# A change to a kernel

A Trainium2 kernel in raw Bass. Each change is traced through the code before it is run; then its result is given, and at the end why.

## The inputs

From the reference program:

~~~python
kernel_name = 'mk_lm_tower_d1_tok_ids1024_r4_69df43'
~~~

The reference program's inputs, by name, type and shape:

~~~text
x: int32 [32, 512]
L0_tok_W: float32 [256, 50257]
L0_attn_Win_f: float32 [1024, 256]
L0_attn_convw_f: float32 [512, 4]
L0_attn_convb_f: float32 [512]
L0_attn_Wx_f: float32 [80, 512]
L0_attn_Wdt_f: float32 [512, 16]
L0_attn_bdt_f: float32 [512]
L0_attn_Alog_f: float32 [512, 32]
L0_attn_Dp_f: float32 [512]
L0_attn_Wout_f: float32 [256, 512]
L0_attn_ln_g_f: float32 [256]
L0_attn_ln_b_f: float32 [256]
L0_attn_Win_b: float32 [1024, 256]
L0_attn_convw_b: float32 [512, 4]
L0_attn_convb_b: float32 [512]
L0_attn_Wx_b: float32 [80, 512]
L0_attn_Wdt_b: float32 [512, 16]
L0_attn_bdt_b: float32 [512]
L0_attn_Alog_b: float32 [512, 32]
L0_attn_Dp_b: float32 [512]
L0_attn_Wout_b: float32 [256, 512]
L0_attn_ln_g_b: float32 [256]
L0_attn_ln_b_b: float32 [256]
L0_attn_Wfuse: float32 [256, 512]
L0_attn_bfuse: float32 [256]
L0_ffn_ln1_weight: float32 [256]
L0_ffn_ln1_bias: float32 [256]
L0_ffn_ln2_weight: float32 [256]
L0_ffn_ln2_bias: float32 [256]
L0_ffn_qkv_weight: float32 [384, 256]
L0_ffn_proj_weight: float32 [256, 256]
L0_ffn_router_weight: float32 [256, 8]
L0_ffn_moe_w1: float32 [8, 256, 512]
L0_ffn_moe_w2: float32 [8, 512, 256]
~~~

## The kernel

This version passes the check below. Parts that the changes do not touch are left out, as marked.

~~~python
import numpy as np
from collections import namedtuple
from contextlib import ExitStack
import concourse.bass as bass
from concourse import mybir
F32 = mybir.dt.float32
F32R = mybir.dt.float32r
BF16 = mybir.dt.bfloat16
I32 = mybir.dt.int32
U32 = mybir.dt.uint32
ALU = mybir.AluOpType
ACT = mybir.ActivationFunctionType
AX_X = mybir.AxisListType.X
P = 128
DM = 256
# ... lines 16 to 25 left out
SEQ = 512
NSEQ = 32
TT = SEQ // P
PAD = TAPS - 1
EPS = 1e-5
DIRS = 2
# ... lines 32 to 35 left out
def mamba_stage(nc, tok_ids, table, w, h1_dram):
    ctx = ExitStack()
    with ctx:
        def sb(name, shape, dt=F32):
            return ctx.enter_context(nc.sbuf_tensor(name, shape, dt))
# ... lines 41 to 60 left out
        cvec = sb("cvec", [P, DM])
# ... lines 62 to 65 left out
        smask0 = sb("smask0", [NS, P])
        ids = sb("ids", [P, (NSEQ + 2) * TT], I32)
        idc = sb("idc", [P, TT], I32)
        g = sb("g", [P, TT, DM])
        stats = sb("stats", [P, TT, 6])
        mv = sb("mv", [P, TT, 2])
        rstd = sb("rstd", [P, TT])
        nmean = sb("nmean", [P, TT])
# ... lines 74 to 80 stand in the diff
        xd = [sb(f"xd{d}", [P, SEQ]) for d in range(DIRS)]
        bcp = sb("bcp", [NS, SEQ])
        bb = [sb(f"bb{d}", [P, 2, SEQ]) for d in range(DIRS)]
        v = sb("v", [P, MD, SEQ])
        y = sb("y", [P, MD, SEQ])
        lg = sb("lg", [P, MD, SEQ])
        wk = sb("wk", [P, MD, SEQ])
        yz = sb("yz", [P, MD, SEQ])
# ... lines 89 to 96 left out
        dgt = sb("dgt", [P, MD])
        dct = sb("dct", [P, 1])
        dall = sb("dall", [P, 1])
        live = sb("live", [P, DIRS], I32)
        eh = sq[:, 0, :]
        pj = [ctx.enter_context(nc.psum_tensor(f"pj{i}", [P, SEQ], F32)) for i in range(MD)]
        px = ctx.enter_context(nc.psum_tensor("px", [P, SEQ], F32))
        pss = ctx.enter_context(nc.psum_tensor("pss", [P, SEQ], F32))
# ... lines 105 to 111 stand in the diff
        S = {n: sem("m_" + n) for n in names}
        block = ctx.enter_context(nc.Block())
        def wait_apart(eng, semaphore, value):
            value = value if isinstance(value, int) else eng.to_reg(value)
            eng.wait_ge(S["c_tab"], 1)
            eng.wait_ge(semaphore, value)
        def last_tap(m):
            return 6 * (m // 2) + 5 + m % 2
# ... lines 120 to 123 left out
        def weights(eng, d):
# ... lines 125 to 134 left out
            for dst, name in ((convb, "convb"), (bdt, "bdt"), (dp, "Dp"), (lng, "ln_g")):
                eng.dma_start(dst[d][:], k[name]).then_inc(done, 16)
# ... lines 137 to 141 left out
        @block.sync
        def _(sp):
            sp.dma_start(ids[:], tok_ids).then_inc(S["ld_ids"], 16)
            weights(sp, 0)
            def broadcast(t, d):
                if not (isinstance(t, int) and t < 2):
                    wait_apart(sp, S["hc_ok"], t - 1)
                wait_apart(sp, S["xd_ok"], t + 1)
# ... lines 150 to 159 stand in the diff
                with sp.If(go > 0):
                    with sp.Fori(1, NS) as n:
                        c = sp.snap(sp_count)
                        if not (isinstance(t, int) and t == 0):
                            sp.wait_ge(S["hc_ok"], t)
                        wait_apart(sp, S["e_y"], c * MD + 1)
                        for i in range(2):
                            row = bc_dram[d][bass.ds(n + NS * i, 1), :].squeeze(0)
                            sp.dma_start(bb[1 - d][:, i, :], row.partition_broadcast(P)).then_inc(S["e_bc"], 16)
                        sp.reg_add(sp_count, sp_count, 1)
                    wait_apart(sp, S["e_y"], sp.snap(sp_count) * MD + 1)
                with sp.Else():
# ... lines 172 to 178 stand in the diff
                    t = 2 * s + d
# ... lines 180 to 194 stand in the diff
            pool.memset(ones[:], 1.0).then_inc(S["c_tab"], 1)
            pool.wait_ge(S["c_tab"], 1)
            pool.memset(eps[:], EPS).then_inc(S["c_tab"], 1)
            pool.wait_ge(S["c_tab"], 2)
            pool.memset(neg_half[:], -0.5).then_inc(S["c_tab"], 1)
            pool.wait_ge(S["c_tab"], 3)
            pool.memset(ident[:], 0.0).then_inc(S["c_tab"], 1)
            pool.wait_ge(S["c_tab"], 4)
            pool.affine_select(out=ident[:], in_=ident[:], compare_op=ALU.not_equal, fill=1.0, base=0,
                               pattern=[[-1, P]], channel_multiplier=1).then_inc(S["c_tab"], 1)
            pool.wait_ge(S["c_tab"], 5)
            pool.affine_select(out=smask0[:], in_=ones[0:NS, :], compare_op=ALU.is_gt, fill=0.0, base=0,
                               pattern=[[0, P]], channel_multiplier=1).then_inc(S["c_tab"], 1)
            pool.wait_ge(S["c_tab"], 6)
            pool.wait_ge(S["ld_ids"], 16)
            def gather(s):
# ... lines 211 to 217 stand in the diff
                    pool.indirect_dma_start(out=g[:, j, :], out_offset=None, in_=table,
                                            in_offset=bass.IndirectOffsetOnAxis(ap=idc[:, j:j + 1].bitcast(U32), axis=0)
                                            ).then_inc(S["gath"], 16)
            def ln_scale(s):
                wait_apart(pool, S["st_ok"], s + 1)
                if not (isinstance(s, int) and s == 0):
                    wait_apart(pool, S["xn_ok"], TT * s)
                pool.tensor_scalar(r4[:], mv[:, :, 1], 1.0, EPS, ALU.mult, ALU.add).then_inc(S["lnv_ok"], 1)
                pool.tensor_scalar(nmean[:], mv[:, :, 0], -1.0, 0.0, ALU.mult, ALU.add).then_inc(S["lnv_ok"], 1)
                pool.wait_ge(S["lnv_ok"], 2 * s + 2)
                pool.tensor_tensor(rstd[:], r4[:], neg_half[:], ALU.pow).then_inc(S["lnr_ok"], 1)
                pool.wait_ge(S["lnr_ok"], 2 * s + 1)
                pool.tensor_tensor(shift[:], nmean[:], rstd[:], ALU.mult).then_inc(S["lnr_ok"], 1)
            def row_scale(t):
                pool.wait_ge(S["rv_ok"], t + 1)
# ... lines 233 to 248 stand in the diff
                dst = h1_dram[bass.ds(s * SEQ, SEQ), :].rearrange("(j p) c -> p j c", p=P)
                pool.dma_start(dst, fb[d][:], accum_op=ALU.add).then_inc(S["acc"], 16)
            def scan_inputs(t, d):
                pool.wait_ge(S["dt_ok"], t + 1)
                for m in range(MD):
                    pool.tensor_tensor(wk[:, m, :], v[:, m, :], uc[d][:, m, :], ALU.mult).then_inc(S["dtu_ok"], 1)
                pool.wait_ge(S["bcast"], 16 * (t + 1))
# ... lines 256 to 260 left out
            def add_input(t, d):
                for h in range(NP):
                    mm = slice(2 * h, 2 * h + 2)
                    wait_apart(pool, S["q_ok"], NP * t + h + 1)
                    wait_apart(pool, S["du_ok"], MD * t + 2 * h + 2)
                    pool.wait_ge(S["c_tab"], 1)
                    pool.dma_start(qq[:, mm, :].rearrange("p m n -> p (m n)"),
                                   uc[d][:, mm, :].rearrange("p m n -> p (m n)"), accum_op=ALU.add
# ... lines 269 to 276 stand in the diff
                for d in range(DIRS):
                    t = 2 * s + d
                    add_input(t, d)
# ... lines 280 to 287 stand in the diff
                        row_scale(t - 1)
                    if d == 0:
                        gather(s + 2)
                    scan_inputs(t + 1, 1 - d)
            slots(0, True)
            with pool.Fori(1, NSEQ) as s:
                slots(s, False)
            add_rows(2 * NSEQ - 2, 0, NSEQ - 1)
# ... lines 296 to 301 stand in the diff
            weights(act, 1)
            def scan_weights():
                for d in range(DIRS):
                    act.activation(wdta[d][2 * NS:NX, :], wdt[d][2 * NS:NX, :], ACT.Abs).then_inc(S["prep_a"], 1)
                act.wait_ge(S["prep_v"], 2 * DIRS)
                for d in range(DIRS):
                    act.activation(amat[d][:], amat[d][:], ACT.Exp).then_inc(S["prep_a"], 1)
# ... lines 309 to 312 left out
            def row_var(t):
# ... lines 314 to 316 left out
                act.activation(r2[:], pss[:, 0:TT], ACT.Identity, bias=eps[:], scale=1.0 / DM).then_inc(S["rv_ok"], 1)
            def ln_apply(s):
                act.wait_ge(S["lnr_ok"], 2 * s + 2)
                if not (isinstance(s, int) and s == 0):
                    act.wait_ge(S["xt_ps"], KD * s)
                for j in range(TT):
                    act.activation(xn[:, j, :], g[:, j, :], ACT.Identity, bias=shift[:, j:j + 1],
                                   scale=rstd[:, j:j + 1]).then_inc(S["xn_ok"], 1)
            def xt_copy(s):
                for k in range(KD):
                    act.wait_ge(S["xt_ps"], KD * s + k + 1)
                    act.activation(xt[0][:, k, :], pj[k][:], ACT.Copy).then_inc(S["xt_ok"], 1)
            def last_tap_and_bias(t, d, tiles):
                tap = TAPS - 1
                for m in tiles:
# ... lines 332 to 335 left out
                    act.activation(uc[d][:, m, :], pj[m][:], ACT.Identity, bias=convb[d][:, m:m + 1],
# ... lines 337 to 352 left out
            def v_copy(t, d, tiles):
                for m in tiles:
# ... lines 355 to 358 left out
                    act.activation(v[:, m, :], pj[m][:], ACT.Identity, bias=bdt[d][:, m:m + 1]
# ... lines 360 to 374 left out
            def softplus_sum(t, halves=range(NP)):
                for h in halves:
# ... lines 377 to 381 left out
                    act.activation(wk[:, mm, :], y[:, mm, :], ACT.Identity, bias=1.0).then_inc(S["w_ok"], 1)
# ... lines 383 to 411 left out
            def more_states(t, d):
                wait_apart(act, S["fl_ok"], 3 * t + 3)
                go = act.value_load(live[0:1, d:d + 1], min_val=0, max_val=1)
                with act.If(go > 0):
                    with act.Fori(1, NS) as n:
                        c = act.snap(act_count)
                        for m in range(MD):
                            act.wait_ge(S["e_h"], c * MD + m + 1)
                            act.wait_ge(S["h_ok"], MD * t + m + 1)
                            act.activation(y[:, m, :], v[:, m, :], ACT.Exp, scale=amat[d][:, m, bass.ds(n, 1)]
                                           ).then_inc(S["e_da"], 1)
                        act.reg_add(act_count, act_count, 1)
                    wait_apart(act, S["e_y"], act.snap(act_count) * MD + 1)
                with act.Else():
                    act.nop()
# ... lines 427 to 449 left out
            act.wait_ge(S["c_tab"], 2)
# ... lines 451 to 464 left out
            def slots(s, first):
                for d in range(DIRS):
                    t = 2 * s + d
                    front(t + 1, 1 - d, not (first and d == 0))
                    more_states(t, d)
# ... lines 470 to 486 left out
            with act.Fori(1, NSEQ) as s:
                slots(s, False)
            project_copies(2 * NSEQ - 1, range(KD))
            row_var(2 * NSEQ - 1)
            finish(2 * NSEQ - 1, 1)
        @block.tensor
        def _(pe):
            mm = nc.tensor.matmul
            pe.wait_ge(S["c_tab"], 5)
            def fused_bias():
                weights_in(pe)
                pe.wait_ge(S["rows_ok"], 1)
# ... lines 499 to 503 left out
            def turn_x(s):
                pe.wait_ge(S["xn_ok"], TT * (s + 1))
                for k in range(KD):
# ... lines 507 to 510 left out
                    i.then_inc(S["xt_ps"], 1)
# ... lines 512 to 565 left out
            def row_squares(t, last=False):
                pe.wait_ge(S["sq_ok"], KD * (t + 1))
                if not last:
# ... lines 569 to 616 left out
            pe.wait_ge(S["prep_w"], 1)
# ... lines 618 to 622 left out
            with pe.Fori(1, NSEQ) as s:
                slots(s, False)
            fusion(2 * NSEQ - 1, 1)
            row_squares(2 * NSEQ - 1, True)
        @block.vector
        def _(dve):
            tt, ts, stt = nc.vector.tensor_tensor, nc.vector.tensor_scalar, nc.vector.scalar_tensor_tensor
            dve.wait_ge(S["c_tab"], 6)
# ... lines 631 to 635 left out
            def bias_rows():
# ... lines 637 to 641 left out
                i.then_inc(S["rows_ok"], 1)
                for d in range(DIRS):
                    nc.vector.tensor_reduce(almin[d][:], amat[d][:, :, 1:NS], AX_X, ALU.min).then_inc(S["prep_v"], 1)
                    dve.wait_ge(S["prep_v"], 2 * d + 1)
                    ts(amat[d][:], amat[d][:], ALOG_TOP, None, ALU.min).then_inc(S["prep_v"], 1)
            def out_weights():
                for d in range(DIRS):
                    nc.vector.tensor_reduce(wmean[:, d, :], wout[d][:], AX_X, ALU.add).then_inc(S["prep_v"], 1)
                dve.wait_ge(S["prep_v"], 3 * DIRS)
                ts(wmean[:], wmean[:], 1.0 / DM, None, ALU.mult).then_inc(S["prep_v"], 1)
                dve.wait_ge(S["prep_v"], 3 * DIRS + 1)
                dve.wait_ge(S["ct_ok"], 1)
                nc.vector.tensor_copy(cvec[:], po[0][:, 0:DM]).then_inc(S["prep_v"], 1)
                for d in range(DIRS):
# ... lines 656 to 659 left out
                    tt(alb[d][:], almin[d][:], bdt[d][:], ALU.add)
                    i = ts(alok[d][:], almin[d][:], DEAD_LOG, None, ALU.is_gt)
                i.then_inc(S["prep_w"], 1)
                dve.wait_ge(S["prep_w"], 1)
            def ln_stats(s):
                dve.wait_ge(S["gath"], 16 * TT * (s + 1))
                if not (isinstance(s, int) and s == 0):
                    dve.wait_ge(S["xn_ok"], TT * s)
# ... lines 668 to 673 left out
                i.then_inc(S["st_ok"], 1)
            def xt_low(s):
                for k in range(KD):
                    dve.wait_ge(S["xt_ok"], KD * s + k + 1)
                    tt(xt[1][:, k, :], pj[k][:], xt[0][:, k, :].bitcast(F32), ALU.subtract).then_inc(S["xl_ok"], 1)
            def conv(t, d):
                for pair, n in ((0, 0), (0, 1), (0, 2), (1, 0), (1, 1), (1, 2)):
# ... lines 681 to 683 left out
                    for m in (2 * pair, 2 * pair + 1):
# ... lines 685 to 688 left out
                        stt(uc[d][:, m, to], pj[m][:, of], convw[d][:, m, tap:tap + 1], uc[d][:, m, to],
                            ALU.mult, ALU.add).then_inc(S["cv"], 1)
# ... lines 691 to 705 left out
            def dead_mask(t, d):
                dve.wait_ge(S["cnt_ps"], t + 1)
                nc.vector.tensor_reduce(dct[:], px[:, 8:8 + MD], AX_X, ALU.add).then_inc(S["fl_ok"], 1)
# ... lines 709 to 713 left out
            def over_pair(row):
                return row.unsqueeze(1).to_broadcast([P, 2, SEQ])
# ... lines 716 to 723 left out
            def softplus_end(t):
                dve.wait_ge(S["d0_ok"], NP * (t + 1))
                stt(v[:], v[:], 0.0, wk[:], ALU.max, ALU.add).then_inc(S["dt_ok"], 1)
            def scan(t, d):
                step = slice(None) if d == 0 else slice(None, None, -1)
                for m in range(MD):
                    dve.wait_ge(S["da_ok"], MD * t + m + 1)
                    dve.wait_ge(S["tp_ok"], MD * t + m + 1)
                    nc.vector.tensor_tensor_scan(tp[:, m, step], y[:, m, step], tp[:, m, step], 0.0, ALU.mult, ALU.add
# ... lines 733 to 740 left out
            def outputs(t, d):
                dve.wait_ge(S["h_ok"], MD * (t + 1))
                tt(tp[:], tp[:], bb[d][:, 1, :].unsqueeze(1).to_broadcast([P, MD, SEQ]), ALU.mult
                   ).then_inc(S["hc_ok"], 1)
            def more_states(t, d):
                wait_apart(dve, S["fl_ok"], 3 * t + 3)
                go = dve.value_load(live[0:1, d:d + 1], min_val=0, max_val=1)
                step = slice(None) if d == 0 else slice(None, None, -1)
                with dve.If(go > 0):
                    with dve.Fori(1, NS) as n:
                        c = dve.snap(dve_count)
                        if not (isinstance(t, int) and t == 0):
                            dve.wait_ge(S["ss_ps"], t)
                        dve.wait_ge(S["e_bc"], 32 * c + 32)
                        for m in range(MD):
                            at = MD * c + m + 1
                            dve.wait_ge(S["e_y"], at)
                            tt(eh, wk[:, m, :], bb[1 - d][:, 0, :], ALU.mult).then_inc(S["e_tp"], 1)
                            dve.wait_ge(S["e_tp"], at)
                            dve.wait_ge(S["e_da"], at)
                            nc.vector.tensor_tensor_scan(sq[:, 0, step], y[:, m, step], sq[:, 0, step], 0.0, ALU.mult, ALU.add
                                                         ).then_inc(S["e_h"], 1)
                            dve.wait_ge(S["e_h"], at + 1)
                            tt(eh, eh, bb[1 - d][:, 1, :], ALU.mult).then_inc(S["e_hc"], 1)
                            dve.wait_ge(S["e_hc"], at)
                            dve.wait_ge(S[f"mix{m // 2}"], 16 * (t + 1))
                            tt(qq[:, m, :], qq[:, m, :], eh, ALU.add).then_inc(S["e_y"], 1)
                        dve.reg_add(dve_count, dve_count, 1)
                    wait_apart(dve, S["e_y"], dve.snap(dve_count) * MD + 1)
                with dve.Else():
                    dve.nop()
            def sums(t):
                for h, mm in pairs():
                    dve.wait_ge(S["hc_ok"], t + 1)
                    dve.wait_ge(S[f"mix{h}"], 16 * (t + 1))
                    tt(tp[:, mm, :], tp[:, mm, :], qq[:, mm, :], ALU.add).then_inc(S["yv_ok"], 1)
# ... lines 777 to 800 left out
            def slots(s):
                for d in range(DIRS):
                    t = 2 * s + d
                    conv(t + 1, 1 - d)
                    dead_part(t, d)
                    scan(t, d)
                    if d == 1:
                        ln_stats(s + 2)
# ... lines 809 to 817 stand in the diff
                    dead_mask(t + 1, 1 - d)
                    softplus_end(t + 1)
            slots(0)
            with dve.Fori(1, NSEQ) as s:
                slots(s)
NCH = 32
BB = 16
# ... lines 825 to 833 left out
GD = NG * HD
# ... lines 835 to 838 left out
CORES = 3
GROUP = 32
RANKS = 2 * P
X_ROWS = NSEQ * SEQ + PAIR
# ... lines 843 to 847 left out
NTILE = NSEQ * SEQ // P
FF = 512
MF = FF // P
CAP = -(-NSEQ * SEQ * TOP * 5 // (NE * 4))
HALF = 256
HT = HALF // P
MAX_PAIRS = NSEQ * SEQ // PAIR
# ... lines 855 to 857 left out
def attention_stage(nc, w, h1_dram, out, xd_dram, moe):
    ctx = ExitStack()
    with ctx:
        def sb(name, shape, dt=F32):
            return ctx.enter_context(nc.sbuf_tensor(name, shape, dt))
# ... lines 863 to 869 left out
        ident = moe.ident
# ... lines 871 to 881 left out
        core = [sb(f"a_core{i}", [P, TT, DM]) for i in range(CORES)]
# ... lines 883 to 901 left out
        expert = moe.expert
        seen = sb("a_seen", [P, NE])
        ones = sb("a_ones", [P, P], BF16)
        before = sb("a_before", [P, P], BF16)
# ... lines 906 to 915 left out
        both = sb("a_both", [P, TT, NE], BF16)
# ... lines 917 to 936 left out
        zero = moe.zero
# ... lines 938 to 942 left out
        S = {n: ctx.enter_context(nc.semaphore("a_" + n)) for n in names}
        block = ctx.enter_context(nc.Block())
        def wait_apart(eng, *waits):
            waits = [(s, v if isinstance(v, int) else eng.to_reg(v)) for s, v in waits]
            eng.wait_ge(S["c0"], 1)
            for semaphore, value in waits:
                if not (isinstance(value, int) and value <= 0):
                    eng.wait_ge(semaphore, value)
# ... lines 951 to 953 left out
        h1_v = h1_dram.rearrange("(s b) c -> b s c", s=NSEQ)
        out_v = out[0:NSEQ * SEQ, :].rearrange("(s b) c -> b s c", s=NSEQ)
        @block.sync
        def _(sp):
            for dst, name in ((wq, "wq"), (wr, "wr")):
                src = w[name].rearrange("(k p) j e -> p k j e", p=P) if name == "wq" else \
                    w[name].rearrange("(k p) e -> p k e", p=P)
                sp.dma_start(dst[:], src).then_inc(S["ld_w"], 16)
# ... lines 962 to 964 left out
            def load(c):
                for j in range(TT):
                    sp.dma_start(h1[c % RING][:, j, :], h1_v[bass.ds(c * BB + 4 * j, 4), :, :]
                                 ).then_inc(S[f"ld_h{c % RING}"], 16)
            def results(c):
                for j in range(TT):
                    sp.dma_start(out_v[bass.ds(c * BB + 4 * j, 4), :, :], bs[:, j, :]).then_inc(S["st_b"], 16)
# ... lines 972 to 980 left out
            def expert_weights():
                for dst, name, of in ((moe.w1s, "moe_w1", "(k p) f -> p k f"), (moe.w2s, "moe_w2", "(m p) c -> p m c")):
                    rows = DM if name == "moe_w1" else FF
                    sp.dma_start(dst[0][:], w[name][0:rows, :].rearrange(of, p=P)).then_inc(S["ld_e"], 16)
            def empty_rows():
                sp.wait_ge(S["plan_ok"], 1)
                for e in range(NE):
                    row = sp.value_load(moe.plan[0:1, 1, e:e + 1], min_val=0, max_val=NE * X_ROWS - PAIR)
                    sp.dma_start(xd_dram[bass.ds(row, PAIR), :].rearrange("(p j) c -> p j c", p=P), moe.zero[:]
                                 ).then_inc(S["zst"] if e == 0 else moe.emptied, 16)
            for c in range(RING - 1):
                load(c)
            for c in range(NCH + 1):
# ... lines 994 to 996 left out
                if c == 3:
                    sp.wait_ge(S["tab"], TABLES_R)
                    sp.dma_start(out[NSEQ * SEQ:NSEQ * SEQ + PAIR, :].rearrange("(p j) c -> p j c", p=P),
                                 moe.zero[:, :, 0:DM]).then_inc(S["zst"], 16)
# ... lines 1001 to 1008 left out
        def _(pool):
# ... lines 1010 to 1031 left out
            for n, (tile, of) in enumerate(((kb, cmask[rows, :]), (qt, ident[rows, rows]))):
                pool.tensor_copy(tile[rows].rearrange("p b g t -> p (b g) t"),
                                 of.unsqueeze(1).to_broadcast([S_A, BB * NG, S_A])).then_inc(S["c0"], 1)
# ... lines 1035 to 1058 left out
            def scales1(c):
                wait_apart(pool, (S["st1"], 2 * c + 2), (S["core_ok"], TT * c))
                pool.tensor_scalar(ve[:, 0, :], mv[:, :, 1], 1.0, EPS, ALU.mult, ALU.add).then_inc(S["rq1"], 1)
                pool.tensor_scalar(ve[:, 1, :], mv[:, :, 1], 1.0 + EPS, EPS * EPS, ALU.mult, ALU.add
                                   ).then_inc(S["rq1"], 1)
                pool.wait_ge(S["rq1"], 3 * c + 2)
                pool.tensor_tensor(rs1[:], ve[:], nh[:].unsqueeze(1).to_broadcast([P, 2, TT]), ALU.pow
# ... lines 1066 to 1071 left out
            def scales2(c):
                wait_apart(pool, (S["st2"], 2 * c + 2), (S["x2_ok"], TT * c))
                pool.tensor_scalar(ve2[:], mv2[:, :, 1], 1.0, EPS, ALU.mult, ALU.add).then_inc(S["ve2"], 1)
                pool.wait_ge(S["ve2"], c + 1)
                pool.tensor_tensor(rr2[:], ve2[:], nh[:], ALU.pow).then_inc(S["rr2"], 1)
            def per_row(tile, i):
                return tile[:, 4 * i:4 * i + 4, :].unsqueeze(3).to_broadcast([P, 4, NG, S_A])
# ... lines 1079 to 1083 left out
            def base(c):
# ... lines 1085 to 1087 left out
                pool.tensor_tensor(bs[:], hh[:], h1[c % RING][:], ALU.add).then_inc(S["bs_ok"], 1)
            def send(c, tiles=range(TT)):
                wait_apart(pool, (S["rt"], ROUTES * (c + 1)))
                for j in tiles:
                    for k in range(TOP):
                        pool.indirect_dma_start(out=xd_dram, out_offset=bass.IndirectOffsetOnAxis(
                            ap=idx[:, k, j:j + 1].bitcast(U32), axis=0), in_=xs[c % SENDS][:, j, :], in_offset=None
                            ).then_inc(S["scat"], 16)
            def routing_tables():
# ... lines 1097 to 1124 left out
                pool.iota(zero[:, :, TOKEN], [[1, PAIR // P]], base=NSEQ * SEQ, channel_multiplier=PAIR // P,
# ... lines 1126 to 1150 left out
        def _(act):
            act.wait_ge(S["ld_w"], 16 * 5)
            def lt_copy(c):
                for k in range(KD):
                    act.wait_ge(S["t1_ps"], KD * c + k + 1)
                    act.activation(lt[:, k, :], B[k][:], ACT.Identity, bias=lnb[:, 0, k:k + 1],
# ... lines 1157 to 1169 left out
            def vs_copy(c):
                act.wait_ge(S["qk_ps"], QT * (c + 1))
                after(act, "v_ps", 2 * c)
                each = B[2][GD:P, :].rearrange("p (b s) -> p b s", b=BB).unsqueeze(2)
                act.activation(vs[GD:P], each.to_broadcast([GD, BB, NG, S_A]), ACT.Copy).then_inc(S["qk_ok"], 1)
# ... lines 1175 to 1179 left out
            def pt_copy(c, banks):
                for n in banks:
                    i = BANKS[n]
                    act.wait_ge(S["pt_ps"], 4 * c + n + 1)
                    after(act, "av_ps", 2 * c)
                    act.activation(pt[:, 4 * i:4 * i + 4, :], A[i][:].rearrange("p (b n) -> p b n", b=4), ACT.Copy
                                   ).then_inc(S["pt_ok"], 1)
            def ao_copy(c, half):
                for n in (2 * half, 2 * half + 1):
# ... lines 1189 to 1192 left out
                    for h in range(2):
                        dst = ao[GD * h:GD * (h + 1), :, i * P:(i + 1) * P].rearrange("p q (b s) -> p q b s", b=4)
                        act.activation(dst, src[:, 2 * h:2 * h + 2], ACT.Copy).then_inc(S["ao_ok"], 1)
            def x2t_copy(c):
                for k in range(KD):
                    act.wait_ge(S["t2_ps"], KD * c + k + 1)
                    after(act, "lg_ps", c)
                    act.activation(x2t[:, k, :], A[2 + k][:], ACT.Identity, bias=lnb[:, 1, k:k + 1],
# ... lines 1201 to 1215 left out
            def slot(c):
                exp(c, 0)
                exp(c, 1)
                if not (isinstance(c, int) and c < 2):
                    second_odds(c - 2)
                if c + 1 < NCH:
                    for q in range(NQ):
                        q_copy(c + 1, q)
                if c > 0:
# ... lines 1225 to 1233 stand in the diff
                ao_copy(c, 0)
                ao_copy(c, 1)
                if c + 1 < NCH:
                    k_copy(c + 1, range(2, NG))
                    vs_copy(c + 1)
                if c + 2 < NCH:
                    act.wait_ge(S["qk_ps"], QT * (c + 2))
# ... lines 1241 to 1251 left out
            act.activation(moe.w1[0][0][:], moe.w1s[0][:], ACT.Copy).then_inc(S["hi_ok"], 1)
            act.activation(moe.w2[0][0][:], moe.w2s[0][:], ACT.Copy).then_inc(S["hi_ok"], 1)
            act.wait_ge(S["hi_ok"], 2)
        @block.tensor
        def _(pe):
# ... lines 1257 to 1309 left out
            def products(c, half):
                pe.wait_ge(S["v_ok"], 2 * (c + 1))
                if c + 1 < NCH:
                    pe.wait_ge(S["qk_ok"], QK * (c + 1) + 2 * half + 2)
                pe.wait_ge(S["pt_ok"], 4 * c + 2 * half + 2)
                for b in range(4):
                    for n in range(2):
                        i = BANKS[2 * half + n]
                        o = mm(B[half][GD * n:GD * (n + 1), b * P:(b + 1) * P], vb[:, 4 * i + b, :], pt[:, 4 * i + b, :],
                               start=True, stop=True)
                o.then_inc(S["av_ps"], 1)
# ... lines 1321 to 1328 left out
            def turn2(c, last=False):
                pe.wait_ge(S["x2_ok"], TT * (c + 1))
                if not last:
# ... lines 1332 to 1347 left out
            def turn_logits(c):
                pe.wait_ge(S["lgt_ok"], c + 1)
                after(pe, "lg_ok", c)
                nc.tensor.transpose(B[3][:, 0:P], lgt[:], ident[:]).then_inc(S["lg_ps"], 1)
# ... lines 1352 to 1364 left out
            def slot(c):
# ... lines 1366 to 1369 left out
                if c > 0:
                    turn2(c - 1)
                if c > 1:
                    ranks(c - 2)
                if c + 1 < NCH:
                    qk(c + 1, (2,))
                if c > 0:
# ... lines 1377 to 1387 stand in the diff
                    turn1(c + 2)
            for c in range(NCH):
                slot(c)
            ranks(NCH - 2)
            turn2(NCH - 1, True)
            pe.wait_ge(S["rt"], ROUTES * (NCH - 2) + PICKS + 2)
            router(NCH - 1)
            turn_logits(NCH - 1)
# ... lines 1396 to 1414 left out
        def _(dve):
# ... lines 1416 to 1432 left out
            def v_copy(c):
                for i in range(2):
                    dve.wait_ge(S["v_ps"], 2 * c + i + 1)
                    after(dve, "av_ps", 2 * c)
                    tt(vb[:, 8 * i:8 * i + 8, :], B[V_BANK[i]][:].rearrange("p (b n) -> p b n", b=8),
                       vmask[:].unsqueeze(1).to_broadcast([P, 8, NG * HD]), ALU.mult).then_inc(S["v_ok"], 1)
            def less_max(c, banks):
                for n in banks:
# ... lines 1441 to 1446 left out
                    tt(ss[:, 4 * i:4 * i + 4], each,
                       mx[:, 4 * i:4 * i + 4, :].unsqueeze(3).to_broadcast([P, 4, NG, S_A]), ALU.subtract
                       ).then_inc(S["sub_ok"], 1)
            def sums(c):
                for n, i in enumerate(BANKS):
                    dve.wait_ge(S["ex_ok"], 4 * c + n + 1)
                    nc.vector.tensor_reduce(sm[:, 4 * i:4 * i + 4, :], ss[:, 4 * i:4 * i + 4], AX_X, ALU.add
                                            ).then_inc(S["red"], 1)
                    dve.wait_ge(S["red"], 8 * c + n + 5)
                    nc.vector.reciprocal(rs[:, 4 * i:4 * i + 4, :], sm[:, 4 * i:4 * i + 4, :]).then_inc(S["rc_ok"], 1)
            def add_projection(c):
                dve.wait_ge(S["core_ok"], TT * (c + 1))
                dve.wait_ge(S["root_ok"], 2 * c + 2)
                for n, i in enumerate((1, 0)):
                    dve.wait_ge(S["pr_ps"], 2 * c + n + 1)
                    after(dve, "bs_ok", c)
                    for j in (2 * i, 2 * i + 1):
                        last = stt(hh[:, j, :], core[c % CORES][:, j, :], step[:, c * TT + j:c * TT + j + 1],
                                   A[i][:, (j % 2) * DM:(j % 2 + 1) * DM], ALU.mult, ALU.add)
                    last.then_inc(S["hh_ok"], 1)
# ... lines 1467 to 1482 left out
            def keep_logits(c):
                dve.wait_ge(S["lg_ps"], c + 1)
                if not (isinstance(c, int) and c == 0):
                    dve.wait_ge(S["rt"], ROUTES * (c - 1) + PICKS)
                nc.vector.tensor_copy(lgc[:], B[3][:, 0:P].rearrange("p (j e) -> p j e", j=TT)[:, :, 0:NE]
                                      ).then_inc(S["lg_ok"], 1)
            def per_token(col):
                return col.unsqueeze(2).to_broadcast([P, TT, NE])
            def per_expert(tile):
                return tile[:].unsqueeze(1).to_broadcast([P, TT, NE])
            def pick_experts(c):
# ... lines 1494 to 1496 left out
                for k in range(TOP):
# ... lines 1498 to 1502 left out
                    stt(flag[:], flag[:], float(NE), per_expert(expert), ALU.mult, ALU.add).then_inc(S["rt"], 1)
# ... lines 1504 to 1508 left out
                    if k == 0:
                        stt(rest[:], hot[0][:], MASKED, lgc[:], ALU.mult, ALU.add).then_inc(S["rt"], 1)
                        dve.wait_ge(S["rt"], ROUTES * c + n + 6)
                    n += 6
                tt(both[:], hot[0][:], hot[1][:], ALU.add).then_inc(S["rt"], 1)
                tt(both_all[:, bass.ds(c * TT, TT), :], hot[0][:], hot[1][:], ALU.add).then_inc(S["rt"], 1)
                tt(gap[:], top[:, 1, :], top[:, 0, :], ALU.subtract).then_inc(S["rt"], 1)
            def next_rows(c):
                dve.wait_ge(S["rk_ps"], c + 1)
                tt(row[:], B[3][:, RANKS:RANKS + TT * NE].rearrange("p (j e) -> p j e", j=TT), per_expert(seen), ALU.add
                   ).then_inc(S["rt"], 1)
                dve.wait_ge(S["rt"], ROUTES * c + PICKS + 1)
                tt(seen[:], seen[:], B[3][:, RANKS + TT * NE:RANKS + (TT + 1) * NE], ALU.add).then_inc(S["rt"], 1)
            def place(c):
# ... lines 1523 to 1526 left out
                ts(whole[:], odds[:], 1.0, None, ALU.add).then_inc(S["rt"], 1)
                for k in range(TOP):
                    dve.wait_ge(S["rt"], at + 3 + k)
                    nc.vector.tensor_reduce(dest[:, k, :], hrow[k][:], AX_X, ALU.add).then_inc(S["rt"], 1)
                dve.wait_ge(S["rt"], at + 5)
                nc.vector.reciprocal(first[:], whole[:]).then_inc(S["rt"], 1)
                ts(token[:], token[:], float(BB), None, ALU.add).then_inc(S["rt"], 1)
# ... lines 1534 to 1553 left out
            def slot(c):
                first = isinstance(c, int) and c == 0
                if not first:
                    add_projection(c - 1)
                    stats2(c - 1)
                less_max(c, (0, 1))
                v_copy(c)
                if not first:
                    normalise2(c - 1)
                less_max(c, (2, 3))
                sums(c)
# ... lines 1565 to 1574 stand in the diff
                    normalise(c + 2)
            for c in range(NCH):
                slot(c)
            add_projection(NCH - 1)
            stats2(NCH - 1)
            normalise2(NCH - 1)
            next_rows(NCH - 2)
            place(NCH - 2)
            keep_logits(NCH - 1)
# ... lines 1584 to 1586 left out
            def routing():
                nc.vector.tensor_reduce(total[:], both_all[:].rearrange("p t e -> p e t"), AX_X, ALU.add
# ... lines 1589 to 1594 left out
                tt(over[:], count_of.unsqueeze(2).to_broadcast(shape), steps[:].unsqueeze(1).to_broadcast(shape),
                   ALU.is_gt).then_inc(S["seq"], 1)
                tt(planf[:, 1, :], B[0][0:1, NE:2 * NE], row0[0:1, :], ALU.add).then_inc(S["seq"], 1)
                n += 2
                dve.wait_ge(S["seq"], n)
                nc.vector.tensor_reduce(turns[:], over[:], AX_X, ALU.add).then_inc(S["seq"], 1)
                n += 1
                dve.wait_ge(S["seq"], n)
                ts(planf[:, 0, :], turns[0:1, :], 1.0, None, ALU.add).then_inc(S["seq"], 1)
                n += 1
                dve.wait_ge(S["seq"], n)
                nc.vector.tensor_copy(moe.plan[:], planf[:]).then_inc(S["plan_ok"], 1)
                half = NTILE // 2
                for i in range(2):
                    same_v = A[i][:].rearrange("p (t e) -> p t e", e=NE)
                    for e in range(NE):
                        start = 0.0 if i == 0 else rank[:, half - 1, e:e + 1]
                        out = rank[:, half * i:half * (i + 1), e]
                        nc.vector.tensor_tensor_scan(out, onef[:, 0:half], same_v[:, :, e], start, ALU.mult, ALU.add
# ... lines 1614 to 1616 left out
                for i in range(2):
                    part = A[2 + i][:].rearrange("p (t e) -> p t e", e=NE)
                    rows = rank[:, half * i:half * (i + 1), :]
                    tt(rows, rows, part, ALU.add).then_inc(S["seq"], 1)
                    n += 1
                dve.wait_ge(S["seq"], n)
                tt(rank[:], rank[:], base_of.unsqueeze(1).to_broadcast(block_shape), ALU.add).then_inc(S["seq"], 1)
# ... lines 1624 to 1628 left out
                nc.vector.tensor_reduce(few[:], inside[:].rearrange("p t e -> p e t"), AX_X, ALU.add
                                        ).then_inc(S["few_ok"], 1)
                dve.wait_ge(S["hi_ok"], 1)
                tt(moe.w1[0][1][:], moe.w1s[0][:], moe.w1[0][0][:].bitcast(F32), ALU.subtract).then_inc(S["low_ok"], 1)
                dve.wait_ge(S["kept_ps"], 1)
                ts(moe.kept[:], inside_of, -0.5, None, ALU.add).then_inc(S["seq"], 1)
# ... lines 1635 to 1638 left out
def expert_stage(nc, w1_dram, w2_dram, lnw_dram, xd_dram, out, moe):
    ctx = ExitStack()
    with ctx:
        def sb(name, shape, dt=F32):
            return ctx.enter_context(nc.sbuf_tensor(name, shape, dt))
        plan, expert, kept, ident, zero, emptied, w1s, w2s, w1, w2 = moe
# ... lines 1645 to 1658 left out
        names = """c0 ld_w0 ld_w1 hi_ok w1_ok w2_ok ld_x0 ld_x1 t_ps xf_ok xt_ok split f1_ps af_ok a_ok f2_ps y_ok st0 st1
          slot_ok part_ok share_ok to_ok""".split()
        S = {n: ctx.enter_context(nc.semaphore("e_" + n)) for n in names}
        block = ctx.enter_context(nc.Block())
        def wait_apart(eng, *waits):
            waits = [(S[s], v if isinstance(v, int) else eng.to_reg(v)) for s, v in waits]
            eng.wait_ge(S["c0"], 1)
            for semaphore, value in waits:
                eng.wait_ge(semaphore, value)
        def experts(eng, name, turn, weights=None, weights_ahead=None):
            done = eng.alloc_register(name)
            eng.reg_mov(done, 0)
            with eng.Fori(0, NE // 2) as pair:
                for i in range(2):
                    e = 2 * pair + i
                    turns = eng.value_load(plan[0:1, 0, bass.ds(e, 1)], min_val=1, max_val=MAX_PAIRS)
                    if weights:
                        weights(pair, i, eng.snap(done))
                    with eng.Fori(0, turns) as c:
# ... lines 1678 to 1683 left out
        def _(sp):
# ... lines 1685 to 1687 left out
            def turn(pair, i, c, q):
                for n in range(2):
                    sp.wait_ge(S["t_ps"], 2 * q + n + 1)
                    sp.wait_ge(S["slot_ok"], 2 * q + n + 1)
                    rows = xd_dram[bass.ds((2 * pair + i) * X_ROWS + c * PAIR + n * HALF, HALF), :]
                    sp.dma_start(x[n][:], rows.rearrange("(p j) c -> p j c", p=P)).then_inc(S[f"ld_x{n}"], 16)
            q = experts(sp, "e_sp", turn, all_emptied)
            for n in range(2):
                sp.wait_ge(S["t_ps"], 2 * q + n + 1)
                sp.wait_ge(S["slot_ok"], 2 * q + n + 1)
                sp.dma_start(x[n][:], xd_dram[0:HALF, :].rearrange("(p j) c -> p j c", p=P)
# ... lines 1699 to 1701 left out
        def _(pool):
# ... lines 1703 to 1705 left out
            def load_weights(e, i):
                pool.dma_start(w1s[i][:], w1_dram[bass.ds(e * DM, DM), :].rearrange("(k p) f -> p k f", p=P)
                               ).then_inc(S[f"ld_w{i}"], 16)
                pool.dma_start(w2s[i][:], w2_dram[bass.ds(e * FF, FF), :].rearrange("(m p) c -> p m c", p=P)
# ... lines 1710 to 1718 left out
            def turn(pair, i, c, q):
                for n in range(2):
                    pool.wait_ge(S["y_ok"], HT * (2 * q + n + 3))
                    wait_apart(pool, ("to_ok", 2 * q + n + 1))
                    for j in range(HT):
                        pool.indirect_dma_start(out=out, out_offset=bass.IndirectOffsetOnAxis(
                            ap=to[n][:, j:j + 1].bitcast(U32), axis=0), in_=y[n][:, j, :], in_offset=None,
                            compute_op=ALU.add).then_inc(S[f"st{n}"], 16)
# ... lines 1727 to 1731 left out
        def _(pe):
# ... lines 1733 to 1749 left out
            def first_product(q, i):
                pe.wait_ge(S["xt_ok"], 2 * q + 4)
# ... lines 1752 to 1778 left out
        def _(act):
# ... lines 1780 to 1785 left out
            def move(q, n):
                act.wait_ge(S["t_ps"], 2 * q + n + 3)
                act.wait_ge(S["xt_ok"], 2 * q + n + 1)
                for k in range(KD):
                    o = act.activation(xf[n][:, k, :], pt[n][:, k, :], ACT.Identity, bias=ln[:, 1, k:k + 1],
# ... lines 1791 to 1821 left out
        def _(dve):
            tt, ts, stt = nc.vector.tensor_tensor, nc.vector.tensor_scalar, nc.vector.scalar_tensor_tensor
            dve.nop().then_inc(S["xt_ok"], 2)
# ... lines 1825 to 1829 left out
            def shares(q, n, e):
# ... lines 1831 to 1833 left out
                stt(part[n][:], slot[n][:, :, FIRST - DM], expert[:, bass.ds(e, 1)], slot[n][:, :, AHEAD - DM],
                    ALU.is_equal, ALU.mult).then_inc(S["part_ok"], 1)
                dve.wait_ge(S["part_ok"], 4 * q + 2 * n + 1)
                tt(part[n][:], part[n][:], slot[n][:, :, SECOND - DM], ALU.add).then_inc(S["part_ok"], 1)
                dve.wait_ge(S["part_ok"], 4 * q + 2 * n + 2)
                stt(share[n][:], slot[n][:, :, TOKEN - DM], kept[:, bass.ds(e, 1)], part[n][:], ALU.is_lt, ALU.mult
                    ).then_inc(S["share_ok"], 1)
            def split_x(q, n):
# ... lines 1842 to 1846 left out
                tt(xt[1][:, :, half], xf[n][:], xt[0][:, :, half].bitcast(F32), ALU.subtract).then_inc(S["xt_ok"], 1)
# ... lines 1848 to 1862 left out
                split_x(0, n)
            def turn(pair, i, c, q):
                for m in range(MF):
                    split_a(q, m)
                for n in range(2):
                    shares(q, n, 2 * pair + i)
                    split_x(q + 1, n)
# ... lines 1870 to 1876 stand in the diff
    with ExitStack() as ctx:
        def sb(name, shape, dt=F32):
            return ctx.enter_context(nc.sbuf_tensor(name, shape, dt))
        moe = ExpertTiles(
            plan=sb("plan", [1, 2, NE], I32),
            expert=sb("expert", [P, NE]),
            kept=sb("kept", [P, NE]),
            ident=sb("ident2", [P, P]),
            zero=sb("r_zero", [P, PAIR // P, XW]),
            emptied=ctx.enter_context(nc.semaphore("r_emptied")),
            w1s=[sb(f"e_w1s{i}", [P, KD, FF]) for i in range(2)],
# ... lines 1888 to 1894 stand in the diff
def mamba_layout(i):
    out = {}
    for d, suffix in enumerate("fb"):
        def g(name):
            return i[f"L0_attn_{name}_{suffix}"]
        wx = g("Wx")
        out[f"Win{d}"] = g("Win").T
# ... lines 1902 to 1911 left out
def attention_layout(i):
    f = "L0_ffn_"
    w = i[f + "qkv_weight"].reshape(NG, NQ + 2, HD, DM)
    ln = {n: np.stack([per_chunk(i[f + "ln1_" + n]), per_chunk(i[f + "ln2_" + n])], 1) for n in ("weight", "bias")}
    return dict(
# ... lines 1917 to 1920 left out
        lnb=ln["bias"],
# ... lines 1922 to 1925 left out
def ids_layout(x):
    ids = x.reshape(NSEQ, TT, P).transpose(2, 0, 1).reshape(P, NSEQ * TT)
    return np.concatenate([ids, np.zeros((P, 2 * TT), ids.dtype)], 1)
def kernel(**inputs):
# ... lines 1930 to 1935 left out
    handles = {k: nc.dram_tensor("in_" + k, v.shape, mybir.dt.from_np(v.dtype), kind="ExternalInput").ap()
               for k, v in arrays.items()}
    out = nc.dram_tensor("out", [NSEQ * SEQ + PAIR, DM], F32, kind="ExternalOutput").ap()
    build(nc, handles, out)
    results = _run(nc, [{"in_" + k: v for k, v in arrays.items()}], core_ids=[0]).results
    return np.asarray(results[0]["out"])[:NSEQ * SEQ].reshape(NSEQ, SEQ, DM)
~~~

## The check

Each version is built for the chip and then run in the instruction-level simulator with its race detector on. The run must end, and the outputs must be finite and agree with the reference within bounds. A version can fail by a data race, a semaphore race, a deadlock, NaN or inf, wrong values, a read of memory that it has not written, or a refusal by the build. The simulator fills memory that was never written with NaN and refuses most reads of bytes that still belong to an earlier tile. The race detector takes semaphore waits and drains, with what follows from them, as order. Queue order serves between TensorE's matmuls and transposes, except in the row-tile case below; on another engine it does not order a compute instruction's write after an earlier compute instruction's read, whatever the distance. It also counts as data races, when nothing orders them, two engines on one PSUM bank and 32-partition quadrant, reads included; two matmuls from different row tiles of one tiling mode into one bank and quadrant; and two Pool instructions in which different Q7 cores both read or both write the same 16 partitions, the cores being counted from each operand's start partition. A wait on an engine's compute instruction covers its earlier compute instructions. Most reads of SBUF or PSUM bytes last written under another tensor's name are refused, padding included.

## Change 1, to the kernel above

~~~diff
--- before.py
+++ after.py
@@ -74,7 +74,6 @@
         shift = sb("shift", [P, TT])
         xn = sb("xn", [P, TT, DM])
         xt = [sb(f"xt{h}", [P, KD, SEQ], F32R) for h in range(2)]
-        h0c = sb("h0c", [P, 2, TT, DM])
         fb = [sb(f"fb{i}", [P, TT, DM]) for i in range(2)]
         uc = [sb(f"uc{d}", [P, MD, SEQ]) for d in range(DIRS)]
         zs = [sb(f"zs{d}", [P, MD, SEQ]) for d in range(DIRS)]
@@ -105,7 +104,7 @@
         po = [ctx.enter_context(nc.psum_tensor(f"po{i}", [P, SEQ], F32)) for i in range(KD)]
         bc_dram = [nc.dram_tensor(f"bc{d}", [2 * NS, SEQ], F32).ap() for d in range(DIRS)]
         names = """c_tab cv xl_ok ld_win0 ld_win1 ld_w0 ld_w1 ld_ids prep_a win_ok split
-          rows_ok prep_w prep_v idc_ok gath st_ok lnv_ok lnr_ok xn_ok xt_ps xt_ok h0_ok
+          rows_ok prep_w prep_v idc_ok gath bias st_ok lnv_ok lnr_ok xn_ok xt_ps xt_ok
           u_ps a_ok z_ps z_ok uc_ok xd_ps xd_ok bc_ok bcast xd_st dt_ps v_ok vc_ok y_ok l_ok w_ok g_ok
           d0_ok dt_ok dtu_ok tp_ok da_ok h_ok hc_ok q_ok du_ok mix0 mix1 yv_ok yz_ok xm_ok qd_ps gt_ok ct_ok cnt_ps
           fl_ok s_ps o_ps fo_ok sq_ok ss_ps rv_ok rr_ok f_ps fin_ok h1_st acc gt2 e_bc e_da e_tp e_h e_hc e_y""".split()
@@ -150,10 +149,10 @@
                 sp.dma_start(bc_dram[d], xd[d][0:2 * NS, :]).then_inc(S["xd_st"], 16)
                 sp.wait_ge(S["xd_st"], 16 * (t + 1))
                 sp.dma_start(bb[d][:], bc_dram[d][0:2 * NS:NS, :].partition_broadcast(P)).then_inc(S["bcast"], 16)
-            def store_residual(s):
-                sp.wait_ge(S["h0_ok"], s + 1)
+            def store_rows(s):
+                wait_apart(sp, S["gath"], 16 * TT * (s + 1))
                 dst = h1_dram[bass.ds(s * SEQ, SEQ), :].rearrange("(j p) c -> p j c", p=P)
-                sp.dma_start(dst, h0c[:, bass.ds(s % 2, 1)].squeeze(1)).then_inc(S["h1_st"], 16)
+                sp.dma_start(dst, g[:]).then_inc(S["h1_st"], 16)
             def more_states(t, d):
                 wait_apart(sp, S["fl_ok"], 3 * t + 3)
                 go = sp.value_load(live[0:1, d:d + 1], min_val=0, max_val=1)
@@ -172,7 +171,8 @@
                     sp.nop()
             sp_count = sp.alloc_register("sp_states")
             sp.reg_mov(sp_count, 0)
-            store_residual(0)
+            store_rows(0)
+            store_rows(1)
             broadcast(0, 0)
             def slots(s):
                 for d in range(DIRS):
@@ -180,15 +180,11 @@
                     more_states(t, d)
                     broadcast(t + 1, 1 - d)
                     if d == 1:
-                        store_residual(s + 1)
+                        store_rows(s + 2)
             slots(0)
-            with sp.Fori(1, NSEQ - 1) as s:
+            with sp.Fori(1, NSEQ) as s:
                 slots(s)
-            last = NSEQ - 1
-            for d in range(DIRS):
-                more_states(2 * last + d, d)
-                broadcast(2 * last + d + 1, 1 - d)
-            sp.wait_ge(S["h1_st"], 16 * NSEQ)
+            sp.wait_ge(S["h1_st"], 16 * (NSEQ + 2))
             sp.wait_ge(S["bcast"], 16 * (2 * NSEQ + 1))
         @block.gpsimd
         def _(pool):
@@ -211,7 +207,7 @@
                 if not (isinstance(s, int) and s == 0):
                     pool.wait_ge(S["gath"], 16 * TT * s)
                     pool.wait_ge(S["xn_ok"], TT * s)
-                    pool.wait_ge(S["h0_ok"], s)
+                    pool.wait_ge(S["h1_st"], 16 * s)
                 pool.tensor_copy(idc[:], ids[:, bass.ds(s * TT, TT)]).then_inc(S["idc_ok"], 1)
                 wait_apart(pool, S["idc_ok"], s + 1)
                 for j in range(TT):
@@ -233,16 +229,16 @@
                 if not (isinstance(t, int) and t == 0):
                     pool.wait_ge(S["fin_ok"], TT * t)
                 pool.tensor_tensor(r3[:], r2[:], neg_half[:], ALU.pow).then_inc(S["rr_ok"], 1)
-            def keep_residual(s):
-                if not (isinstance(s, int) and s < 2):
-                    pool.wait_ge(S["h1_st"], 16 * (s - 1))
-                pool.wait_ge(S["prep_v"], 3 * DIRS + 2)
-                pool.wait_ge(S["gath"], 16 * TT * (s + 1))
-                pool.tensor_tensor(h0c[:, bass.ds(s % 2, 1)].squeeze(1), g[:],
-                                   cvec[:].unsqueeze(1).to_broadcast([P, TT, DM]), ALU.add).then_inc(S["h0_ok"], 1)
+            def add_bias(s):
+                wait_apart(pool, S["prep_v"], 3 * DIRS + 2)
+                wait_apart(pool, S["h1_st"], 16 * (s + 1))
+                pool.wait_ge(S["c_tab"], 1)
+                dst = h1_dram[bass.ds(s * SEQ, SEQ), :].rearrange("(j p) c -> p j c", p=P)
+                pool.dma_start(dst, cvec[:].unsqueeze(1).to_broadcast([P, TT, DM]), accum_op=ALU.add
+                               ).then_inc(S["bias"], 16)
             def add_rows(t, d, s):
                 wait_apart(pool, S["fin_ok"], TT * (t + 1))
-                wait_apart(pool, S["h1_st"], 16 * (s + 1))
+                wait_apart(pool, S["bias"], 16 * (s + 1))
                 if not (isinstance(t, int) and t == 0):
                     wait_apart(pool, S["acc"], 16 * t)
                 pool.wait_ge(S["c_tab"], 1)
@@ -269,8 +265,8 @@
                                    ).then_inc(S[f"mix{h}"], 16)
             gather(0)
             ln_scale(0)
-            keep_residual(0)
             gather(1)
+            add_bias(0)
             ln_scale(1)
             scan_inputs(0, 0)
             def slots(s, first):
@@ -280,8 +276,7 @@
                     if not first:
                         add_rows(t - 2, d, s - 1)
                     if d == 0:
-                        pool.wait_ge(S["hc_ok"], t + 1)
-                        keep_residual(s + 1)
+                        add_bias(s + 1)
                     else:
                         ln_scale(s + 2)
                     if not (first and d == 0):
@@ -296,6 +291,7 @@
             row_scale(2 * NSEQ - 1)
             add_rows(2 * NSEQ - 1, 1, NSEQ - 1)
             pool.wait_ge(S["acc"], 16 * DIRS * NSEQ)
+            pool.wait_ge(S["bias"], 16 * (NSEQ + 1))
             pool.wait_ge(S["gath"], 16 * TT * (NSEQ + 2))
         @block.scalar
         def _(act):
@@ -809,9 +805,9 @@
                     bc_product(t + 1, 1 - d)
                     outputs(t, d)
                     more_states(t, d)
-                    sums(t)
                     if d == 0:
                         xt_low(s + 1)
+                    sums(t)
                     gate(t, d)
                     dead_test(t + 1, 1 - d)
                     softplus(t + 1)
@@ -1225,9 +1221,9 @@
                     x2t_copy(c - 1)
                 exp(c, 2)
                 exp(c, 3)
+                pt_copy(c, (0, 1))
                 if c > 0:
                     turned_logits(c - 1)
-                pt_copy(c, (0, 1))
                 if c + 1 < NCH:
                     k_copy(c + 1, range(2))
                 pt_copy(c, (2, 3))
@@ -1377,11 +1373,11 @@
                     router(c - 1)
                 turn_p(c, 0)
                 turn_p(c, 1)
-                if c > 0:
-                    turn_logits(c - 1)
                 products(c, 0)
                 turn_p(c, 2)
                 turn_p(c, 3)
+                if c > 0:
+                    turn_logits(c - 1)
                 products(c, 1)
                 project(c)
                 if c + 2 < NCH:
@@ -1565,10 +1561,10 @@
                 if c + 2 < NCH:
                     stats1(c + 2)
                 if not first:
-                    keep_logits(c - 1)
                     if not (isinstance(c, int) and c < 2):
                         next_rows(c - 2)
                         place(c - 2)
+                    keep_logits(c - 1)
                 if not first:
                     pick_experts(c - 1)
                 if c + 2 < NCH:
@@ -1870,7 +1866,7 @@
                     keep_slots(q + 1, n)
             experts(dve, "e_dve", turn, weights, weights_ahead)
 def build(nc, h, out):
-    h1_dram = nc.dram_tensor("h1_rows", [NSEQ * SEQ, DM], F32).ap()
+    h1_dram = nc.dram_tensor("h1_rows", [(NSEQ + 2) * SEQ, DM], F32).ap()
     xd_dram = nc.dram_tensor("expert_in", [NE * X_ROWS, XW], F32).ap()
     mamba_w = [{k[:-1]: v for k, v in h.items() if k.endswith(str(d))} for d in range(DIRS)]
     mamba_stage(nc, h["ids"], h["table"], mamba_w, h1_dram)
@@ -1888,7 +1884,7 @@
             w2s=[sb(f"e_w2s{i}", [P, MF, DM]) for i in range(2)],
             w1=[[sb(f"e_w1{i}{h}", [P, KD, FF], F32R) for h in range(2)] for i in range(2)],
             w2=[[sb(f"e_w2{i}{h}", [P, MF, DM], F32R) for h in range(2)] for i in range(2)])
-        attention_stage(nc, h, h1_dram, out, xd_dram, moe)
+        attention_stage(nc, h, h1_dram[0:NSEQ * SEQ, :], out, xd_dram, moe)
         expert_stage(nc, h["moe_w1"], h["moe_w2"], h["ln2"], xd_dram, out, moe)
 def per_chunk(v):
     return v.reshape(-1, P).T
~~~

### Trace

1. Hunks in order.
   - SBUF: `h0c` is removed.
   - Semaphores: `h0_ok` is removed and `bias` added.
   - SP: `store_residual` becomes `store_rows`, which stores `g` to `h1_dram` on `gath`. The prologue has stores 0 and 1, the slot has `s + 2`, and the loop runs to `NSEQ`.
   - `gather` waits `h1_st` instead of `h0_ok`.
   - Pool: `keep_residual` becomes `add_bias`, an accumulating DMA of `cvec`. `add_rows` waits `bias`.
   - Pool prologue: `gather(1)` comes before `add_bias(0)`. In the slot the `hc_ok` wait is gone, and a final `bias` wait is added.
   - Mamba DVE: `xt_low(s + 1)` moves before `sums(t)`.
   - Attention ACT: `pt_copy(c, (0, 1))` moves before `turned_logits(c - 1)`.
   - Attention PE: `turn_logits(c - 1)` moves after `turn_p(c, 3)`.
   - Attention DVE: `keep_logits(c - 1)` moves after `next_rows(c - 2)` and `place(c - 2)`.
   - `h1_dram` grows to 34·512 rows, and attention receives the first 32·512.

2. Can `g` be overwritten while SP stores it? `store_rows(s)` waits `gath` ≥ 64(s+1), and `gather(s+1)` waits `h1_st` ≥ 16(s+1). At s=0 gather 1 needs 16, which is store 0. At s=16 gather 17 needs 272, which is stores 0 to 16. Only one store is ever in flight, so no partial increments mix. The other readers are covered by `xn_ok` ≥ 4s. This is ordered by `pool.wait_ge(S["h1_st"], 16 * s)`.

3. Does the new SP order hang? `store_rows(1)` needs gather 1, which needs `xn_ok` 4 and `h1_st` 16. Store 0 is already issued, and `ln_apply(0)` needs only `lnr_ok` 2. In slot s, Pool's `add_bias(s+1)` needs store s+1, issued by SP after `broadcast(2s, 0)` in its slot s-1. Pool's earlier `scan_inputs(2s)` needs that broadcast anyway. No cycle appears in the printed lines.

4. Counts at the end. Gathers are 0 to 33, so `gath` is 64·34. Stores are 0 to 33, so `h1_st` is 16·34, equal to `16 * (NSEQ + 2)`. Biases are 0 to 32, so `bias` is 16·33, equal to the new wait. Store 33 ends at row 34·512, the new size. The ids hold 34·4 columns. The broadcasts still reach t=64 (65 in all).

5. Is the accumulate legal and fed? `cvec` is the eighth `prep_v` increment: 4 from `bias_rows`, 2 means, 1 scale, 1 copy. The wait is `3 * DIRS + 2` = 8. It is issued from GpSimd, where the Trainium skill's DMA page puts accumulation, and a source may repeat. The destination names each element once. The store has landed through `h1_st` ≥ 16(s+1).

6. Can two bias DMAs blur the wait in `add_rows`? In slot 1, `add_rows(0, 0, 0)` waits `bias` ≥ 16 with biases 0 and 1 possibly both in flight. The DMA page warns that two DMAs in flight on one semaphore can fill each other's count. Bias 0 is issued before the DMAs of `add_input(0, 0)`, whose `mix` waits stand before `sums(0)`. The chain on to `fin_ok` 4 is partly unseen. If a wait covers the queue's earlier DMAs, bias 0 is inside it. If not, a race remains possible. This stays an open risk, not a certainty.

7. The removed `hc_ok` wait: what did it guard? After it come `row_scale`, `gather(s+2)` and `scan_inputs(t+1)`. The last waits `dt_ok` ≥ t+2, which comes from `softplus_end(t+1)`, after `outputs(t)` on the DVE. Nothing is lost there.

8. `xt_low(s+1)` before `sums(t)`: it would hang if `xt_ok` depended on `yv_ok` for t. The ACT and PE slot bodies are left out, so nothing is claimed.

9. Attention, PE and ACT: could the new order hang? At c=2 PE issues `router(1)`, `turn_p(2,0)`, `turn_p(2,1)` and `products(2,0)`, which waits `pt_ok` ≥ 10. ACT now supplies this before `turned_logits(1)`. Then `turn_p(2,2)` and `turn_p(2,3)` run, and `turn_logits(1)` waits for `lgt_ok` 2. ACT reaches that after `pt_copy(2, (0, 1))`. No cycle is visible. The bank that `router` writes is not printed.

10. Attention, DVE: which bank do the swapped reads touch? `keep_logits` reads `B[3][:, 0:P]`. `next_rows` reads `B[3][:, RANKS:...]` twice, with RANKS = 256. Both are the same 2 KiB bank over all 128 partitions. `turn_logits` writes `B[3][:, 0:P]` from PE. So the question is whether `next_rows(c-2)` and `turn_logits(c-1)` are ordered.

11. Before the change at c=2, the DVE ran `keep_logits(1)` first, which waits `lg_ps` ≥ 2, the increment of `turn_logits(1)`. Thus `next_rows(0)` came after that write.

12. After the change `next_rows(0)` waits only `rk_ps` ≥ 1, from `ranks(0)`. PE issues that early in slot 2, before `router(1)` and `turn_logits(1)`. In the other direction `turn_logits(1)` waits `lgt_ok` ≥ 2 and, through `after(pe, "lg_ok", 1)`, `keep_logits(0)`. The latter belongs to DVE slot 1, before `next_rows(0)`. Neither wait covers the read.

13. Could an unseen wait give the order? Any wait for `next_rows(c-2)` that stood before the old `turn_logits(c-1)`, in `router`, `turned_logits` or earlier, would have hung the passing version, because there `next_rows(c-2)` itself followed `lg_ps` = c. New predecessors are `products(c,0)` and `turn_p(c,2..3)`. The first is printed with `v_ok`, `qk_ok` and `pt_ok` only. `turn_p`'s waits are left out, but its data come from `exp` and probably from the reciprocals of `sums(c)`. The DVE issues `sums(c)` before `stats1(c+2)` and `next_rows(c-2)`.

14. The tail agrees. There `next_rows(NCH - 2)` precedes `keep_logits(NCH - 1)`, and PE carries `pe.wait_ge(S["rt"], ROUTES * (NCH - 2) + PICKS + 2)` before `router(NCH - 1)`. PICKS+2 is exactly `next_rows`' second increment. The slot now has the tail's DVE order, yet prints `router(c - 1)` straight after `if c > 0:` and adds no `rt` wait. The middle trip c=16 pairs `next_rows(14)` with `turn_logits(15)` the same way, and c=31 pairs 29 with 30.

15. Other effects of the DVE swap: `keep_logits` does not touch `rt`, so the ROUTES numbering holds. `lgc` is still filled before `pick_experts(c-1)`.

16. Weighing: the PE write and the DVE read of bank `B[3]` have no wait between them from c=2 on. The skill's PSUM page counts different columns of one bank and quadrant as colliding. That outranks the possible `bias` count blur of step 6 and the unseen orders of step 8. The forecast is a data race by PSUM bank conflict; the remaining doubt is `turn_p`'s and Pool's hidden waits.

Verdict before the run: it fails with a data race (chance of passing: 21 in 100).

### Result

The version failed with a data race.

~~~text
PsumBankConflict: PSUM bank conflict (core 0): DVE READ(a_pb3) and the earlier Activation READ(a_pb3) both use PSUM bank 7, partitions 0-31, and nothing orders them: the earlier instruction is Activation instruction #3027 and engine DVE is only synchronized with Activation instructions through #3024.
Prior Instruction I-6250 : ACT Activation wait:S[a_lg_ps]>=1 out=[dt.float32@a_lgt_set:[[128, 128], [1, 128]]] in=[dt.float32@a_pb3_set+128:[[512, 128], [1, 128]], 0, 1, 0] func=ActivationFunctionType.Copy  update:S[a_lgt_ok]++1
Current Instruction I-13670 : DVE TensorTensor wait:S[a_rk_ps]>=1 out=[dt.float32@a_row_set:[[32, 128], [1, 32]]] in=[dt.float32@a_pb3_set+256:[[512, 128], [1, 32]], dt.float32@a_seen_set:[[8, 128], [0, 4], [1, 8]]] op=AluOpType.add  update:S[a_rt]++1
~~~

## Trying a fix

Steps 12 and 14 found it: `next_rows(0)`, waiting `a_rk_ps` >= 1, is unordered in bank 7 (`a_pb3`). Its reported partner is ACT's read in `turned_logits(1)`, #3027, past DVE's #3024. Moving `keep_logits` set it off; `router(c - 1)`, which feeds that read, needs the tail's `rt` wait before it.

~~~diff
--- before.py
+++ after.py
@@ -1371,4 +1371,6 @@
                     qk(c + 1, (2,))
                 if c > 0:
+                    if c > 1:
+                        pe.wait_ge(S["rt"], ROUTES * (c - 2) + PICKS + 2)
                     router(c - 1)
                 turn_p(c, 0)
~~~

The count is the second increment of `next_rows(c - 2)`, so both of its reads precede the router's write, ACT's read and `turn_logits(c - 1)`. `ranks(c - 2)` is already issued, so its own wait can be met. The new risk is a deadlock if left-out waits behind `sums(c)` or in `stats1(c + 2)` need later PE work. The Mamba block ran before this fault, which makes a hidden fault there less likely. Chance of passing: 85 in 100.

The patched version passed the check.

The run confirms that the added wait orders the reported reads, leaves no reported fault and ends, so the deadlock named as a risk did not occur; a chip was not tried. The patch cures the fault and keeps every reordering of the change. It gives up the overlap of `router(c - 1)` with `next_rows(c - 2)`. That the router feeds ACT's read rests on left-out bodies. The tail already has its wait.

## Why change 1 failed

The deciding rule stands in the check and on the Trainium skill's PSUM page: two engines on one bank and 32-partition quadrant collide, reads and disjoint columns included.

Before the change, `keep_logits(1)` came first and waited `lg_ps` ≥ 2. That count comes from `turn_logits(1)`, which waits `lgt_ok` ≥ 2, so ACT's read had finished before `next_rows(0)` began.

A chip would be harmed where the reads overlap: the PSUM page measured ScalarE-read with VectorE-read raising `PSUM_COLLISION` and mostly returning wrong data.

The trace in hindsight. The forecast of a data race was right. Steps 11 and 12 decided it, and the missing `rt` wait that step 14 pointed out is what the patched version adds. The message names another partner, the ACT read that feeds `lgt_ok`, where step 16 named "The PE write". Whether that write was also unordered in the failing version stays open, since `turn_p`'s waits are left out.

Step 15 is false in "`keep_logits` does not touch `rt`": it waits `ROUTES * (c - 1) + PICKS` on it. It only adds nothing to `rt`, so the numbering does hold.

Step 13 rested partly on left-out lines ("probably from the reciprocals"). The `bias` doubt of step 6 and the `xt_low` doubt of step 8 concern code that the patched version keeps. Its run ended, which rules out the hang that step 8 feared, and no race was reported for step 6.

To carry over. When a PSUM reader is moved ahead of another reader of the same bank on its engine, list the waits it inherited from that neighbour and trace each chain back to every engine that touches the bank and quadrant, readers of other columns included.
